# A change to a kernel

A Trainium2 kernel in raw Bass. Each change is traced through the code before it is run; then its result is given, and at the end why.

## The inputs

From the reference program:

~~~python
kernel_name = 'mk_adj_resnorm_d4_adj_256_a24c0c'
~~~

The reference program's inputs, by name, type and shape:

~~~text
x: float32 [4096, 256]
adj: int32 [4096, 4096]
L0_gnn_W: float32 [4, 256, 64]
L0_gnn_a: float32 [4, 128, 1]
L1_gnn_W: float32 [256, 256]
L1_gnn_a1: float32 [64]
L1_gnn_a2: float32 [64]
L2_gnn_W: float32 [256, 256]
L2_gnn_a_src: float32 [256, 1]
L2_gnn_a_dst: float32 [256, 1]
L2_gnn_W_bcdt: float32 [256, 384]
L2_gnn_b_bcdt: float32 [384]
L2_gnn_abp_w: float32 [128, 256]
L2_gnn_abp_b: float32 [256]
L2_gnn_cp_w: float32 [128, 1]
L2_gnn_cp_b: float32 [1]
L2_gnn_W_hz: float32 [256, 1024]
L2_gnn_b_hz: float32 [1024]
L2_gnn_out_w: float32 [512, 256]
L2_gnn_out_b: float32 [256]
L2_gnn_fe1_w: float32 [256, 512]
L2_gnn_fe1_b: float32 [512]
L2_gnn_fe_ln_g: float32 [512]
L2_gnn_fe_ln_b: float32 [512]
L2_gnn_fe2_w: float32 [512, 256]
L2_gnn_fe2_b: float32 [256]
L2_gnn_A: float32 [128]
L2_gnn_D: float32 [1]
L2_gnn_g1_w: float32 [512, 512]
L2_gnn_g1_b: float32 [512]
L2_gnn_g_ln_g: float32 [512]
L2_gnn_g_ln_b: float32 [512]
L2_gnn_g2_w: float32 [512, 256]
L2_gnn_g2_b: float32 [256]
L2_gnn_ln_g: float32 [256]
L2_gnn_ln_b: float32 [256]
L3_gnn_W: float32 [256, 256]
L3_gnn_b: float32 [256]
L3_gnn_a: float32 [256, 1]
~~~

## The kernel

This version passes the check below. Parts that the changes do not touch are left out, as marked.

~~~python
from contextlib import ExitStack
import concourse.bass as bass
from concourse import mybir
ds = bass.ds
ALU = mybir.AluOpType
ACT = mybir.ActivationFunctionType
AX = mybir.AxisListType
RMAX = bass.bass_isa.ReduceOp.max
F32 = mybir.dt.float32
BF16 = mybir.dt.bfloat16
FP8 = mybir.dt.float8e4
U8 = mybir.dt.uint8
U32 = mybir.dt.uint32
I32 = mybir.dt.int32
P = 128
# ... lines 16 to 25 left out
GT = 4
# ... lines 27 to 29 left out
Q = T // BITS
WORDS = GI // 4
ONE = 0x40404040
BIG = 2.0 ** 60
# ... lines 34 to 44 left out
CREDIT = 2
# ... lines 46 to 48 left out
PACKS = 3
PACKING = (T - PACKED_FIRST) // PACKS
def packs_of(at):
    return range(PACKED_FIRST + at * PACKS, PACKED_FIRST + (at + 1) * PACKS) if at < PACKING else ()
def packed_before(at):
    return PACKED_FIRST + min(at, PACKING) * PACKS
# ... lines 55 to 77 left out
        self.sem, self.start, self.local, self.base = sem, 0, 0, 0
# ... lines 79 to 90 left out
def gnn_kernel(nc, A, out, last_layer=3):
    with ExitStack() as ctx:
        def sb(name, shape, dt=F32):
            return ctx.enter_context(nc.sbuf_tensor(name, shape, dt))
        def sem(name):
            return ctx.enter_context(nc.semaphore(name))
        packed = sb("packed", [P, Q, N // 4], U32)
        x = sb("x", [P, T, F])
        hv = sb("hv", [P, T, F + 1])
        h = hv[:, :, 0:F]
        values = sb("values", [P, 2, T, 2 * KW], BF16)
        above = sb("above", [P, 2, Q, GI], FP8)
        rings = sb("rings", [P, CHUNK * 2 * C + 2 * (2 * Q * WORDS)], U32)
        ring = rings[:, CHUNK * 2 * C:].rearrange("p (o s q w) -> p o s q w", o=2, s=2, q=Q)
        edge = rings[:, 0:2 * Q * WORDS].rearrange("p (s q w) -> p s q w", s=2, q=Q)
        pos = ring[:, 0]
        neg = ring[:, 1]
        srow = sb("srow", [P, 2, GI])
        arena = sb("arena", [P, T * F])
        weights = sb("weights", [P, 2, F + 2 * H])
        avec = sb("avec", [P, 2, F])
        bvec = sb("bvec", [P, F])
        scores = sb("scores", [P, 2 * H, T])
        kscores = sb("kscores", [P, H, T])
        kpass = sb("kpass", [P, 2, T])
        emul = sb("emul", [P, 2, H, T])
        cmul = sb("cmul", [P, 2, H, T])
        zrow = sb("zrow", [P, 3, H, T])
        smax = sb("smax", [P, 2, H])
        srcT = sb("srcT", [P, P])
        sums = sb("sums", [P, 2, GT, 2, C])
        quot = sb("quot", [P, 3, GT, C])
        vtmp_pool = sb("vtmp_pool", [P, 2, CHUNK, C])
# ... lines 124 to 131 stand in the diff
        adj_in = arena[:, 0:4096].bitcast(I32).rearrange("p (s n) -> p s n", s=2)
        adj_bf = arena[:, 4096:8192].bitcast(BF16).rearrange("p (t s n) -> p t s n", t=2, s=2)
        packed_bytes = packed[:, :, :].bitcast(U8)
        vroom = values[:, :, :, :].rearrange("p s t c -> p (s t c)").bitcast(F32)
        tiles_room = vroom[:, T * KW:]
        xT = tiles_room[:, 0:QT * F]
        vtmp_dve = tiles_room[:, QT * F:QT * F + CHUNK * 2 * C].rearrange("p (a n c) -> p a n c", a=2, c=C)
        ex = [vroom[:, i * QT * F:(i + 1) * QT * F].rearrange("p (t f) -> p t f", t=QT) for i in range(3)]
        xT = xT.rearrange("p (t k n) -> p t k n", t=QT, k=2)
        class Room:
            def __init__(self, view):
                self.view, self.at = view, 0
            def take(self, *shape):
                n = 1
                for d in shape:
                    n *= d
                piece = self.view[:, self.at:self.at + n]
                self.at += n
                assert self.at <= self.view.shape[1]
                names = "abc"[:len(shape)]
                if len(shape) == 1:
                    return piece
                return piece.rearrange(f"p ({' '.join(names)}) -> p {' '.join(names)}", **dict(zip(names, shape)))
        room = Room(arena[:, :])
        m_fe1, m_fe2 = room.take(2, DI), room.take(4, F)
        m_bdtc, m_abp = room.take(2, 2 * SD + 1), room.take(F)
        m_hz, m_out = room.take(2, 2 * DI), room.take(4, F)
        m_g1 = room.take(4, DI)
# ... lines 160 to 186 left out
        last_room = w2.rearrange("p d n -> p (d n)")
        o_wide = [wide_g, last_room[:, 0:ET * DI].rearrange("p (t c) -> p t c", t=ET)]
        o_T = [wideT, last_room[:, 2 * GI:4 * GI].rearrange("p (b n) -> p b n", b=4)]
        o_tanh = [wide_tanh, last_room[:, 4 * GI:6 * GI].rearrange("p (b n) -> p b n", b=4)]
        o_diff = [diff, x4[:, 0:ET * F].rearrange("p (t f) -> p t f", t=ET)]
        o_base = [base, x4[:, ET * F:2 * ET * F].rearrange("p (t f) -> p t f", t=ET)]
        o_gate = [gate, wide_e[:, 0, :].rearrange("p (t f) -> p t f", t=ET)]
        x3T = [whT, hsT]
        low3 = [henh[:, 0], henh[:, 1]]
        sums3, scores3 = kscores[:, 0, :], kscores[:, 1:2, :]
        ecol = sb("ecol", [P, 64])
        inv2 = sb("inv2", [P, 2, GT])
        b_col, c_neg, c_pos = cmul[:, 0, 0, :], cmul[:, 0, 1, :], cmul[:, 0, 2, :]
        c_abp, c_hz, c_hz_half = ecol[:, 0:2], ecol[:, 2:10], ecol[:, 10:14]
        c_d, c_cp, c_d_twice, c_one = ecol[:, 14:15], ecol[:, 15:16], ecol[:, 28:29], ecol[:, 24:25]
        top_dt, sum_dt, inv_dt, one_c = (ecol[:, i:i + ET] for i in (16, 18, 20, 22))
        ln_full, ln_half = ecol[:, 32:48], ecol[:, 48:64]
        fe_gain, fe_shift, g_gain, g_shift = (ln_half[:, 4 * i:4 * i + 4] for i in range(4))
        bank = [ctx.enter_context(nc.psum_tensor(f"bank{i}", [P, 512], F32)) for i in range(8)]
        ps_a, ps_b, ps_c, ps_d = (bank[i][:, :] for i in (5, 6, 7, 4))
        ps_o1 = [(ps_b, ps_c), (bank[0][:, :], bank[1][:, :])]
        ps_o3 = [(ps_a, ps_c), (bank[0][:, :], bank[1][:, :])]
        ps_o4 = [ps_a, bank[0][:, :]]
        ps_3T, ps_3h = [bank[2][:, :], bank[3][:, :]], [ps_d, ps_b]
        src_dram = [nc.dram_tensor(f"src_dram{l}", [H * T, P], F32)[:, :] for l in range(3)]
        s_x = sem("x_loaded")
        s_w = sem("weights_loaded")
# ... lines 214 to 220 stand in the diff
        s_const = sem("constants_made")
        s_dve = sem("dve_chain")
        s_pool = sem("pool_chain")
        s_elulow = sem("elu_low")
        s_eluadd = sem("elu_added")
        s_eluexp = sem("elu_exp")
        s_var = sem("variance_made")
        s_rstd = sem("rstd_made")
        s_xmade = sem("x_made")
        s_xtps = sem("xt_in_psum")
        s_xt = sem("xt_made")
        s_hps = sem("h_in_psum")
        s_h = sem("h_made")
        s_tanhin = sem("tanh_in_made")
        s_tanh = sem("tanh_made")
        s_srcps = sem("src_in_psum")
        s_src = sem("src_transposed")
        s_srcst = sem("src_stored")
        s_pmax = sem("partition_max")
        s_max = sem("max_made")
        s_shift = sem("shifts_made")
        s_exps = sem("exps_made")
        s_emul = sem("layer3_weights_made")
        s_vfirst = sem("dve_values_made")
        s_vbig, s_vcast, s_vrest = sem("values_multiplied"), sem("values_cast"), sem("values_rest")
        s_vals = sem("values_made")
        s_srow = [sem("srow_loaded0"), sem("srow_loaded1")]
# ... lines 248 to 275 left out
            "gate_in", "gate", "parts", "fused", "var", "rstd", "normed", "x"))
        block = ctx.enter_context(nc.Block())
        SUMS = NG * H + 1
        @block.sync
        def _(sp):
            def load_vector(dst, src):
                sp.dma_start(dst, src.partition_broadcast(P)).then_inc(s_w, 16)
            def load_weights(l):
                if l == 0:
                    for k in range(2):
                        sp.dma_start(weights[:, k, 0:F].rearrange("p (h d) -> p h d", h=H),
                                     A["L0_gnn_W"][:, k * P:(k + 1) * P, :].rearrange("h p d -> p h d"))\
                            .then_inc(s_w, 16)
                    for s in range(2):
                        for hd in range(H):
                            load_vector(avec[:, s, hd * D:(hd + 1) * D], A["L0_gnn_a"][hd, s * D:(s + 1) * D, 0])
                    return
                sp.dma_start(weights[:, :, 0:F], A[f"L{l}_gnn_W"].rearrange("(k p) f -> p k f", p=P))\
                    .then_inc(s_w, 16)
                if l == 1:
                    for s, name in enumerate(("L1_gnn_a1", "L1_gnn_a2")):
                        for hd in range(H):
                            load_vector(avec[:, s, hd * D:(hd + 1) * D], A[name])
                elif l == 2:
                    load_vector(avec[:, 0, :], A["L2_gnn_a_src"][:, 0])
                    load_vector(avec[:, 1, :], A["L2_gnn_a_dst"][:, 0])
                else:
                    load_vector(bvec[:, :], A["L3_gnn_b"])
# ... lines 304 to 310 stand in the diff
                sp.wait_ge(s_src, l + 1)
                sp.dma_start(src_dram[l], srcT[:, :]).then_inc(s_srcst, 16)
                sp.wait_ge(s_srcst, 16 * (l + 1))
                flat = src_dram[l].rearrange("a b -> (a b)")
                def load(slot, grp):
                    sp.dma_start(srow[:, slot, :], flat[ds(grp * GI, GI)].partition_broadcast(P))\
                        .then_inc(s_srow[slot], 16)
                def load_next(gg, slot):
                    sp.wait_ge(s_above, (gg * 2 + (l * H * NG + slot - 1)) * BITS)
                    load(slot, gg * 2 + slot)
                if l == 2:
                    load(0, 0)
                    load(1, 1)
                    for g in range(2, NG):
                        sp.wait_ge(E.relu, (g - 1) * (BITS * Q))
                        load(g % 2, g)
                    return
                load(0, 0)
                load(1, NG * FRONT[1][0] + FRONT[1][1] if l == 0 else 1)
                first = 1
                if l == 0:
                    for at in range(1, len(FRONT) - 1):
                        for t in packs_of(at - 1):
                            if t > PACKED_FIRST:
                                load_adj(t)
                        p, g = FRONT[at + 1]
                        sp.wait_ge(s_above, at * BITS)
                        load((at + 1) % 2, p * NG + g)
                    first = len(FRONT) // 2
                load_weights(l + 1)
                with sp.Fori(first, H * NG // 2) as gg:
                    for slot in range(2):
                        load_next(gg, slot)
            def e_matrices():
                sp.wait_ge(s_packed, T + CREDIT)
                bcdt = A["L2_gnn_W_bcdt"].rearrange("(k p) f -> p k f", p=P)
                sp.dma_start(m_bdtc[:, :, 0:SD], bcdt[:, :, 0:SD]).then_inc(E.weights, 16)
                sp.dma_start(m_bdtc[:, :, SD:2 * SD], bcdt[:, :, 2 * SD:3 * SD]).then_inc(E.weights, 16)
                for name, m in (("fe1_w", m_fe1), ("W_hz", m_hz), ("fe2_w", m_fe2), ("out_w", m_out),
                                ("g1_w", m_g1)):
                    sp.dma_start(m, A[f"L2_gnn_{name}"].rearrange("(k p) f -> p k f", p=P)).then_inc(E.weights, 16)
                sp.dma_start(m_abp, A["L2_gnn_abp_w"]).then_inc(E.weights, 16)
            def e_rows():
                sp.wait_ge(s_unit, (H + H - 1) * UNITS + CREDIT)
                sp.dma_start(m_g2, A["L2_gnn_g2_w"].rearrange("(k p) f -> p k f", p=P)).then_inc(E.weights, 16)
                sp.dma_start(w_c, A["L2_gnn_W_bcdt"].rearrange("(k p) f -> p k f", p=P)[:, :, SD:2 * SD])\
                    .then_inc(E.rows, 16)
                for dst, src in ((row_A, A["L2_gnn_A"]), (row_cp, A["L2_gnn_cp_w"][:, 0]),
# ... lines 359 to 364 left out
                    sp.dma_start(dst, src.partition_broadcast(P)).then_inc(E.rows, 16)
                for name, c in (("abp_b", c_abp), ("b_hz", c_hz), ("fe_ln_g", ln_full[:, 0:4]),
                                ("fe_ln_b", ln_full[:, 4:8]), ("g_ln_g", ln_full[:, 8:12]),
                                ("g_ln_b", ln_full[:, 12:16])):
                    sp.dma_start(c, A[f"L2_gnn_{name}"].rearrange("(c p) -> p c", p=P),
                                 allow_slow_non_contiguous=True).then_inc(E.rows, 16)
            sp.dma_start(x[:, :, :], A["x"].rearrange("(t p) f -> p t f", p=P)).then_inc(s_x, 16)
# ... lines 372 to 374 left out
            for l in range(4):
# ... lines 376 to 379 left out
                if l == 2:
                    sp.wait_ge(s_h, T * 3 + 1)
# ... lines 382 to 384 left out
                if l == 2:
                    sp.wait_ge(s_exps, 3)
                    sp.dma_start(row["ln_b"], A["L2_gnn_ln_b"].partition_broadcast(P)).then_inc(E.last_row, 16)
                    score_rows(2)
                    sp.wait_ge(E.uT, 4 * EG)
# ... lines 390 to 392 left out
            with sp.Fori(0, QUADS) as q:
                sp.wait_ge(s_xmade, q * QT + (T * NORMS[4] + QT))
                sp.dma_start(out[ds(q * (QT * P), QT * P), :].rearrange("(t p) f -> p t f", p=P),
                             x[:, ds(q * QT, QT), :]).then_inc(s_out, 16)
            sp.wait_ge(s_out, 16 * QUADS)
# ... lines 398 to 401 left out
            factor, hd = (emul[:, kind, p:p + 1], p) if l < 3 else (emul[:, 0, 1:2], 2 * p + kind)
            e = factor[:, :, ds(j0, n)].rearrange("p a n -> p n a")
            part = [values[:, slot, ds(j0, n), kind * KW + i * C:kind * KW + (i + 1) * C] for i in range(PARTS)]
            eng.tensor_copy(big[:, :, D:C], e)
            eng.tensor_tensor(big[:, :, 0:D], h[:, ds(j0, n), hd * D:(hd + 1) * D],
                              e.to_broadcast([P, n, D]), ALU.mult).then_inc(chain.sem, 1)
            eng.wait_ge(chain.sem, chain.next())
            eng.nop(nofuse=True)
            eng.tensor_copy(part[0], big).then_inc(chain.sem, 1)
            eng.wait_ge(chain.sem, chain.next())
            eng.nop(nofuse=True)
            eng.tensor_tensor(rest, big, part[0], ALU.subtract).then_inc(chain.sem, 1)
            eng.wait_ge(chain.sem, chain.next())
            eng.nop(nofuse=True)
            eng.tensor_copy(part[1], rest).then_inc(chain.sem, 1)
            eng.wait_ge(chain.sem, chain.next())
            eng.nop(nofuse=True)
            return eng.tensor_tensor(part[2], rest, part[1], ALU.subtract)
        VALUE_LINKS = 4
        def first_tiles(l, u):
            out = []
            for kind, vtmp in enumerate((vtmp_dve, vtmp_pool)):
                j = slice(u * CHUNK, (u + 1) * CHUNK)
                factor, hd = (emul[:, kind, 0:1, j], 0) if l < 3 else (emul[:, 0, 1:2, j], kind)
                part = [values[:, 0, j, kind * KW + i * C:kind * KW + (i + 1) * C] for i in range(PARTS)]
                out.append((vtmp, factor.rearrange("p a n -> p n a"), h[:, j, hd * D:(hd + 1) * D], part))
            return out
        @block.gpsimd
# ... lines 430 to 435 stand in the diff
            pool.wait_ge(s_pool, chain.next())
            pool.affine_select(out=ident[:, :], in_=ident[:, :], compare_op=ALU.not_equal, fill=1.0,
                               base=0, pattern=[[-1, P]], channel_multiplier=1).then_inc(s_pool, 1)
            pool.wait_ge(s_pool, chain.next())
            pool.memset(minus_half, -0.5).then_inc(s_pool, 1)
            pool.wait_ge(s_pool, chain.next())
            for k in range(BITS):
                last = pool.tensor_scalar(powers[:, k, :], ident[:, :], float(2 ** k), None, ALU.mult)
            last.then_inc(s_const, 1)
            chain.settle()
            def make_rstd(l, q, st=lnst):
                pool.wait_ge(s_var, q + (NORMS[l] * QUADS + 1))
                pool.nop(nofuse=True)
                pool.tensor_scalar(st[:, :, 8:9], st[:, :, 7:8], EPS, None, ALU.add).then_inc(s_pool, 1)
                pool.wait_ge(s_pool, chain.next())
                pool.tensor_tensor(st[:, :, 9:10], st[:, :, 8:9],
                                   minus_half.unsqueeze(2).to_broadcast([P, QT, 1]), ALU.pow)\
                    .then_inc(s_rstd, 1)
            def rstd_of_quads(l):
                for q in range(1, QUADS):
                    make_rstd(l, q, lnst2[:, q % 2])
                chain.settle()
            def global_max(l):
                n = H if l < 2 else 1
                pool.wait_ge(s_pmax, l + 1)
                pool.partition_all_reduce(smax[:, 1, 0:n], smax[:, 0, 0:n], P, RMAX).then_inc(s_max, 1)
            def quotient(l, p, g, par, at=None):
                at = p * NG + g if at is None else at
                pool.wait_ge(s_quot, at + (TURN[l] * H * NG + CREDIT))
# ... lines 465 to 502 left out
            def front():
# ... lines 504 to 508 left out
                pool.wait_ge(s_unit, (NG + 1) * BITS + CREDIT)
# ... lines 510 to 516 left out
            def attention(l):
# ... lines 518 to 522 left out
                for p in range(2 if l == 0 else 0, PASSES[l] - (l == 3)):
# ... lines 524 to 535 left out
                    pool.wait_ge(s_unit, p * UNITS + (CREDIT + TURN[l] * H * UNITS))
# ... lines 537 to 648 left out
        def _(act):
# ... lines 650 to 659 left out
            def elu_exp(q):
                act.wait_ge(s_quot, H * NG - NG + CREDIT + q + 1)
                if q >= 3:
                    act.wait_ge(s_eluadd, q - 2)
                act.activation(ex[q % 3], h[:, q * QT:(q + 1) * QT, :], ACT.Relu, scale=-1.0).then_inc(s_elulow, 1)
                act.wait_ge(s_elulow, q + 1)
                act.activation(ex[q % 3], ex[q % 3], ACT.Exp, scale=-1.0).then_inc(s_eluexp, 1)
            def stats(l):
# ... lines 668 to 672 left out
                if l == 2:
                    act.activation(b_col, emul[:, 0, 0, :], ACT.Exp)
                    act.activation(emul[:, 1, 0, :], emul[:, 0, 0, :], ACT.Exp, scale=SLOPES[2]).then_inc(s_exps, 1)
                elif l < 3:
                    act.activation(e[:, 1], e[:, 0], ACT.Exp, scale=SLOPES[l])
                    act.activation(e[:, 0], e[:, 0], ACT.Exp)
                    act.activation(c, c, ACT.Exp).then_inc(s_exps, 1)
                else:
                    act.activation(emul[:, 0, 0, :], emul[:, 0, 0, :], ACT.Exp).then_inc(s_exps, 1)
            def first_cast(l, u, i):
                for kind, (vtmp, _, _, part) in enumerate(first_tiles(l, u)):
                    act.wait_ge((s_vbig, s_vrest)[i], first_values_before(l) + 2 * u + kind + 1)
                    act.activation(part[i], vtmp[:, i], ACT.Copy).then_inc(s_vcast, 1)
                    yield
            def group(l, p, gg, par, first=False, at=None):
                if at is None:
                    sides, rows = gg * (2 * BITS) + (p * UNITS + par * BITS), gg * 16 + p * (NG // 2) * 16
                else:
                    sides, rows = at * BITS, at // 2 * 16
                def above_of(k, qs):
                    if qs[0] == 0:
                        act.wait_ge(s_sides, sides + (l * H * UNITS + k - 1 + CREDIT))
                        if not first:
                            act.nop(nofuse=True)
                    for q in qs:
                        last = act.activation(above[:, k % 2, q, :], srow[:, par, :], ACT.Relu, scale=BIG,
                                              bias=kpass[:, p % 2, k * Q + q:k * Q + q + 1], saturate=False)
                    if qs[-1] == Q - 1:
                        last.then_inc(s_above, 1)
                def row_there():
                    act.wait_ge(s_srow[par], rows + (l * H * NG // 2 + 1) * 16)
                if not first:
                    row_there()
# ... lines 706 to 711 stand in the diff
                    if k > 0:
                        above_of(k, range(Q))
                    next(one)
                    if k > 0:
                        above_of(k + 1, (0,))
                    next(one)
                    if k > 0:
                        above_of(k + 1, (1,))
                    next(two)
                    next(two)
                    if k > 0:
                        above_of(k + 1, (2, 3))
                    else:
# ... lines 725 to 730 stand in the diff
            def attention(l):
                scores_of(l, 0)
                if l == 0:
                    scores_of(0, 1)
                    for at, (p, g) in enumerate(FRONT):
                        group(0, p, None, at % 2, first=(at == 0), at=at)
                else:
                    for par in range(2):
                        group(l, 0, 0, par, first=(par == 0))
                    with act.Fori(1, NG // 2) as gg:
                        for par in range(2):
                            group(l, 0, gg, par)
                for p in range(1, H):
                    if l > 0 or p > 1:
                        scores_of(l, p)
                    with act.Fori(1 if l == 0 and p == 1 else 0, NG // 2) as gg:
                        for par in range(2):
                            group(l, p, gg, par)
            def first_casts3():
                for u in range(BITS // 2):
                    for i in range(2):
                        for _ in first_cast(3, u, i):
                            pass
            def row_exp(g):
                act.wait_ge(E.shifted, g + 1)
                act.activation(srow[:, g % 2, :], srow[:, g % 2, :], ACT.Exp, scale=B2 / 2).then_inc(E.rowexp, 1)
            def relu(m):
# ... lines 758 to 764 left out
                act.activation(w2[:, m % DEPTH, :], srow[:, g % 2, :], ACT.Relu, scale=b_col[:, jt:jt + 1],
                               bias=c_neg[:, jt:jt + 1]).then_inc(E.relu, 1)
# ... lines 767 to 778 left out
            def dense2():
                act.wait_ge(E.ready, 1)
                def gates(i, b):
# ... lines 782 to 785 left out
                    act.activation(uT[:, b, :], ps[:, 0:EI], ACT.Identity, bias=c_hz[:, b:b + 1])
                    act.activation(z_part[:, b % 2, :], ps[:, EI:2 * EI], ACT.Identity, bias=c_hz[:, 4 + b:5 + b])
                    act.activation(z_tanh[:, b % 2, :], ps[:, EI:2 * EI], ACT.Tanh, scale=0.5,
                                   bias=c_hz_half[:, b:b + 1]).then_inc(E.z, 1)
                def linear(half, ps, gain, shift, lin, tanh, made):
                    for b in (2 * half, 2 * half + 1):
                        src = ps[:, (b % 2) * EI:(b % 2 + 1) * EI]
                        act.activation(lin[:, b, :], src, ACT.Identity, scale=gain[:, b:b + 1],
                                       bias=shift[:, b:b + 1])
                        last = act.activation(tanh[:, b, :], src, ACT.Tanh, scale=gain[:, b:b + 1],
                                              bias=shift[:, b:b + 1])
                    last.then_inc(made, 1)
                def scale_rows(g):
                    act.wait_ge(E.inv, g + 1)
                    for it in range(GT):
                        tile = attn[:, g % 2, it, 0:F]
                        last = act.activation(tile, tile, ACT.Copy, scale=inv2[:, g % 2, it:it + 1])
# ... lines 803 to 814 left out
                def gate_tanh(j):
                    tile = o_gate[j // (EG - 1)]
                    act.wait_ge(E.gate_in, j + 1)
                    act.activation(tile, tile, ACT.Tanh, scale=0.5).then_inc(E.gate, 1)
# ... lines 819 to 834 left out
                for i in range(EG):
                    old, j, g = 2 <= i, i - 2, i // 2
                    for slot in range(SLOTS):
# ... lines 838 to 847 left out
                        if slot == 4:
                            for t in range(ET):
                                act.wait_ge(E.top, i * ET + t + 1)
                                act.activation(dt_exp[:, t, :], bdt[:, t, SD:2 * SD], ACT.Exp,
                                               bias=top_dt[:, t:t + 1], accum_out=sum_dt[:, t:t + 1])\
# ... lines 853 to 879 left out
                        if slot == 15:
                            if i % 2 == 1:
                                copy_bank(g, 2)
                            for b in (2, 3):
                                gates(i, b)
                copy_bank(NG - 1, GT - 1)
                scale_rows(NG - 1)
                copy_xT(0)
                copy_xT(1)
                comb(EG - 2)
                comb(EG - 1)
                copy_h(0)
                tanh3(0)
                act.wait_ge(E.e_silu, EG * 2)
                g_linear(EG - 2)
                copy_h(1)
                copy_xT(2)
                copy_xT(3)
                tanh3(1)
                gate_tanh(EG - 2)
                g_linear(EG - 1)
                for r in (2, 3):
                    copy_h(r)
                    tanh3(r)
                    copy_xT(r + 2)
                gate_tanh(EG - 1)
                for r in range(4, EG):
                    copy_h(r)
# ... lines 908 to 913 stand in the diff
                if l == 1:
                    for q in range(3):
# ... lines 916 to 921 stand in the diff
                        copy_quad_h(l, q)
                stats(l)
                if l < 2:
                    attention(l)
                elif l == 3:
                    first_casts3()
            if last_layer == 2:
                dense2()
            if last_layer == 0:
                for q in range(QUADS):
                    elu_exp(q)
        @block.tensor
        def _(pe):
            def dense(l, q):
                for half in range(2):
                    for i in (2 * half, 2 * half + 1):
                        if l > 0:
                            pe.wait_ge(s_xmade, q * QT + (NORMS[l] * T + i + 1))
                        for k in range(2):
                            last = pe.transpose(bank[half][:, (i % 2 * 2 + k) * P:(i % 2 * 2 + k + 1) * P],
                                                x[:, q * QT + i, k * P:(k + 1) * P], ident[:, :])
                    last.then_inc(s_xtps, 1)
                pe.wait_ge(s_h, q * QT + (l * T + 1))
                width = F + 2 * H
                for i in range(QT):
                    pe.wait_ge(s_xt, q * 2 + (l * 2 * QUADS + i // 2 + 1))
                    for k in range(2):
                        last = pe.matmul(bank[2 + i][:, 0:width], xT[:, i, k, :], weights[:, k, 0:width],
# ... lines 950 to 956 stand in the diff
                        last = pe.matmul(bank[b][:, q * P:(q + 1) * P], adj_bf[:, t % 2, half, j * P:(j + 1) * P],
                                         powers[:, k, :], start=(k == 0 and q == 0),
                                         stop=(k == BITS - 1 and q == Q - 1), skip_group_check=True)
                last.then_inc(s_packmm, 1)
            def pack(t):
                pe.wait_ge(s_packed, t + 1)
                for half in range(2):
                    pack_half(t, half, 6 + t % 2)
            def src_rows(l):
                pe.wait_ge(s_h, T * (l + 1) + 1)
                pe.transpose(bank[4][:, 0:P], scores[:, 0:H, :].rearrange("p h t -> p (h t)"), ident[:, :])\
                    .then_inc(s_srcps, 1)
            def group(l, slot, par, at, packs=(), first=False):
                for k in range(BITS):
                    if first and k % 2 == 0:
                        pe.wait_ge(s_vfirst, first_values_before(l) + k + 2)
                    pe.wait_ge(s_sides, at * BITS + (TURN[l] * H * UNITS + k + 1 + CREDIT))
                    pe.nop(nofuse=True)
                    for q in range(Q):
                        v = values[:, slot, k * Q + q, :]
                        start, final = (k == 0 and q == 0), (k == BITS - 1 and q == Q - 1)
                        for it in range(GT):
                            acc = bank[GT * par + it]
                            rows = slice(it * P, (it + 1) * P)
                            if l < 3:
                                pe.matmul(acc[:, 0:KW], pos[:, k % 2, q, :].bitcast(FP8)[:, rows], v[:, 0:KW],
                                          start=start, stop=final, skip_group_check=True)
                                last = pe.matmul(acc[:, KW:2 * KW], neg[:, k % 2, q, :].bitcast(FP8)[:, rows],
# ... lines 985 to 989 left out
                    if 1 <= k <= 2 * len(packs):
                        n, half = divmod(k - 1, 2)
                        if half == 0:
                            if at == 0:
                                pe.wait_ge(s_src, 1)
                                pe.wait_ge(s_packed, PACKED_FIRST + CREDIT)
                            else:
                                pe.wait_ge(s_banksum, PACKS * (at - 1) + n + 1)
# ... lines 998 to 1011 left out
            def attention(l):
                if l == 0:
                    for at, (p, g) in enumerate(FRONT):
# ... lines 1015 to 1017 left out
                        if at > 0:
                            pe.wait_ge(s_packed, packed_before(at) + CREDIT)
                        group(0, p, at % 2, at, packs_of(at), first=(at == 0))
# ... lines 1021 to 1214 left out
            pe.wait_ge(s_const, 2)
            pe.wait_ge(s_x, 16)
            for i, signal in enumerate((s_unit, s_unit, s_packmm, s_packmm, s_xtps)):
# ... lines 1218 to 1220 left out
                    dense2()
                if l < 3:
                    pe.wait_ge(s_wfix, l + 1)
                    for q in range(QUADS):
                        dense(l, q)
                        if l == 0:
                            pack(q)
                if l < 3:
                    src_rows(l)
                if l != 2:
                    attention(l)
            if last_layer == 2:
                dense2()
        @block.vector
        def _(dve):
            chain = Chain(s_dve)
            def fold_weights(l, n):
                k, side = divmod(n, 2)
                col = F + side * H
                dve.wait_ge(s_w, loaded_weights[l])
                if n > 0:
                    dve.wait_ge(s_fold, 7 * l + 2 * n)
                dve.tensor_tensor(prod, weights[:, k, 0:F], avec[:, side, :], ALU.mult).then_inc(s_fold, 1)
                dve.wait_ge(s_fold, 7 * l + 2 * n + 1)
                if l < 2:
                    last = dve.tensor_reduce(weights[:, k, col:col + H], prod.rearrange("p (h d) -> p h d", h=H),
                                             AX.X, ALU.add)
# ... lines 1248 to 1259 stand in the diff
                                bank[b][:, :].rearrange("p (q n) -> p q n", q=Q)).then_inc(s_packed, 1)
            def add_to_x(l, q):
                xq, hq = (m[:, q * QT:(q + 1) * QT, :] for m in (x, h))
                dve.wait_ge(s_quot, l * H * NG - NG + CREDIT + q + 1)
                if l == 1:
                    dve.wait_ge(s_eluexp, q + 1)
                    dve.scalar_tensor_tensor(out=ex[q % 3], in0=ex[q % 3], scalar=-1.0, in1=hq, op0=ALU.add,
                                             op1=ALU.max).then_inc(s_dve, 1)
                    dve.wait_ge(s_dve, chain.next())
                    dve.tensor_tensor(xq, xq, ex[q % 3], ALU.add).then_inc(s_eluadd, 1)
                    dve.wait_ge(s_eluadd, q + 1)
                else:
                    dve.tensor_tensor(xq, xq, hq, ALU.add).then_inc(s_dve, 1)
                    dve.wait_ge(s_dve, chain.next())
            def quad_stats(l, q):
                st = lnst2[:, q % 2]
                for i in range(QT):
                    last = dve.bn_stats(st[:, i, 0:6], x[:, q * QT + i, :])
                last.then_inc(s_dve, 1)
                dve.wait_ge(s_dve, chain.next())
                for i in range(QT):
                    last = dve.bn_aggr(st[:, i, 6:8], st[:, i, 0:6])
                last.then_inc(s_var, 1)
            def normalize(l, q):
                st = lnst2[:, q % 2]
                dve.wait_ge(s_rstd, q + (NORMS[l] * QUADS + 1))
                for i in range(QT):
# ... lines 1287 to 1372 left out
            def stats(l):
# ... lines 1374 to 1400 left out
                dve.tensor_scalar(kscores[:, :, :], dst, BIG, None, ALU.mult).then_inc(s_shift, 1)
# ... lines 1402 to 1406 left out
            def banks_ready(l, count):
                dve.wait_ge(s_unit, count * BITS + (TURN[l] * H * UNITS + CREDIT))
                dve.wait_ge(s_quot, count + (TURN[l] * H * NG + CREDIT - 2))
# ... lines 1410 to 1415 left out
            def output_norm(q, k):
                xq, hq = (m[:, ds(q * QT, QT), :] for m in (x, h))
                if k == 2:
                    dve.wait_ge(s_quot, q + (2 * H * NG + (PASSES[3] - 1) * NG + 1 + CREDIT))
# ... lines 1420 to 1438 left out
            def group(l, g, gg, par, banks_before, norm=None, first=False, front=None, fold=None):
                if norm is None:
# ... lines 1441 to 1443 left out
                for k in range(BITS):
# ... lines 1445 to 1447 left out
                    if front is None:
# ... lines 1449 to 1451 left out
                    if front is not None and g > 0 and packs_of(g - 1) and k == 0:
                        store_packed(packs_of(g - 1)[PACKS - 1], GT * par + PACKS - 1)
                        dve.wait_ge(s_packed, packed_before(g) + CREDIT)
# ... lines 1455 to 1458 left out
                    if l == 3:
                        dve.wait_ge(s_unit, unit - 1 + CREDIT)
                        dve.tensor_scalar(edge[:, r], words, shift[0], ONE, shift[1], ALU.bitwise_and)\
                            .then_inc(s_sides, 1)
                        if first and k % 2 == 0:
                            first_rests(l, k // 2)
                        if first and k % 2 == 1:
                            first_lasts(l, k // 2)
                    else:
                        dve.tensor_scalar(edge[:, r], words, shift[0], ONE, shift[1], ALU.bitwise_and)\
                            .then_inc(s_dve, 1)
                        if first and k % 2 == 0:
                            first_rests(l, k // 2)
                        dve.wait_ge(s_dve, chain.next())
                        dve.wait_ge(s_above, unit + 1)
                        dve.wait_ge(s_unit, unit - 1 + CREDIT)
                        dve.tensor_tensor(pos[:, r], edge[:, r], above[:, r].bitcast(U32), ALU.bitwise_and)\
                            .then_inc(s_dve, 1)
                        if first and k % 2 == 0:
                            first_lasts(l, k // 2)
                        dve.wait_ge(s_dve, chain.next())
                        dve.tensor_tensor(neg[:, r], edge[:, r], pos[:, r], ALU.bitwise_xor).then_inc(s_sides, 1)
                    if 1 <= k <= GT and banks_before is not None:
                        if k == 1:
                            banks_ready(l, g)
                        summed = sum_parts(l, banks_before, 1 - par, k - 1)
                        if k == GT:
                            summed.then_inc(s_sums, 1)
# ... lines 1487 to 1494 stand in the diff
                        fold_weights(fold, k - GT)
                    if norm is not None:
                        output_norm(norm, k)
            def one_pass(l, p, first=0):
                with dve.Fori(first, NG // 2) as gg:
                    for par in range(2):
                        group(l, p * NG + gg * 2 + par, gg, par, 1 - par)
            def attention(l):
                if l == 0:
                    for at, (p, g) in enumerate(FRONT):
                        group(0, at, None, at % 2, 1 - at % 2 if at else None, first=(at == 0), front=g,
                              fold=1 if at == len(FRONT) - 1 else None)
                    one_pass(0, 1, 1)
                    with dve.Fori(2, H) as p:
                        one_pass(0, p)
                    chain.leave(H * NG)
                    return
                group(l, 0, 0, 0, None, first=True)
                group(l, 1, 0, 1, 0, fold=2 if l == 1 else None)
                one_pass(l, 0, 1)
                if l < 3:
                    with dve.Fori(1, H) as p:
                        one_pass(l, p)
                    chain.leave(H * NG)
                    return
                last_pass = (PASSES[3] - 1) * NG
                for par in range(2):
# ... lines 1522 to 1531 left out
            def dense2():
# ... lines 1533 to 1538 left out
                def wide_in(n, ps_made, ps, tile, bias, added, st, signal):
                    dve.wait_ge(ps_made, n + 1)
                    dve.tensor_tensor(tile, ps, row[bias], ALU.add).then_inc(added, 1)
# ... lines 1542 to 1730 left out
                tanh_scores(5)
                x_norm(EG - 2)
                tanh_in(6)
                fused_norm(EG - 1)
                tanh_scores(6)
                for r in (7, 8):
                    tanh_in(r)
                    tanh_scores(r)
                x_stats(EG - 1)
                tanh_in(9)
                x_norm(EG - 1)
                tanh_scores(9)
                for r in range(10, EG):
                    tanh_in(r)
                    tanh_scores(r)
                chain.settle()
            for i, signal in enumerate((s_sides, s_sides, s_h, s_packed, s_packed)):
                dve.memset(credits[:, 3 + i:4 + i], 0.0).then_inc(signal, 1)
            for it in range(GT):
                dve.memset(bank[it][:, :], 0.0)
                last = dve.memset(bank[GT + it][:, :], 0.0)
            last.then_inc(s_const, 1)
            dve.memset(credits[:, 2:3], 0.0).then_inc(s_sums, 1)
            for l in range(last_layer + 1):
                if l == 3:
                    dense2()
                if l == 0:
                    for n in range(4):
# ... lines 1759 to 1766 stand in the diff
                    between(l)
                if l == 2:
                    stats2()
                else:
                    stats(l)
                    attention(l)
            if last_layer == 2:
                dense2()
            if last_layer < 2:
                between(last_layer + 1)
def kernel(**inputs):
    import numpy as _np
    import concourse.bacc as _bacc
    from concourse import mybir as _mybir
    from concourse.bass_utils import run_bass_kernel_spmd as _run
    nc = _bacc.Bacc("TRN2", target_bir_lowering=False, num_devices=1)
    arrays, args = {}, {}
    for name, a in inputs.items():
        a = _np.ascontiguousarray(a)
        arrays[f"in_{name}_dram"] = a
        args[name] = nc.dram_tensor(f"in_{name}_dram", a.shape, _mybir.dt.from_np(a.dtype),
                                    kind="ExternalInput").ap()
    out = nc.dram_tensor("out_0_dram", (N, F), F32, kind="ExternalOutput").ap()
    gnn_kernel(nc, args, out)
    r = _run(nc, [arrays], core_ids=[0])
    return r.results[0]["out_0_dram"]
~~~

## The check

Each version is built for the chip and then run in the instruction-level simulator with its race detector on. The run must end, and the outputs must be finite and agree with the reference within bounds. A version can fail by a data race, a semaphore race, a deadlock, NaN or inf, wrong values, a read of memory that it has not written, or a refusal by the build. The simulator fills memory that was never written with NaN and refuses most reads of bytes that still belong to an earlier tile.

## Change 1, to the kernel above

~~~diff
--- before.py
+++ after.py
@@ -124,8 +124,9 @@
         prod = zrow[:, :, :, :].rearrange("p a h t -> p (a h t)")[:, 0:F]
         lnst2 = sb("lnst", [P, 2, QT, 16])
         lnst = lnst2[:, 0]
-        exponents = sb("exponents", [P, 1 + GT])
+        exponents = sb("exponents", [P, 2 + GT])
         minus_half, minus_one = exponents[:, 0:1], exponents[:, 1:1 + GT].unsqueeze(2)
+        minus_big = exponents[:, 1 + GT:2 + GT]
         credits = sb("credits", [P, 16])
         ident = sb("ident", [P, P])
         powers = sb("powers", [P, BITS, P], BF16)
@@ -214,7 +215,7 @@
         s_wfix = sem("weights_fixed")
         s_fold = sem("weights_times_a")
         s_adj = [sem("adj_loaded0"), sem("adj_loaded1")]
-        s_adjbf = sem("adj_is_bf16")
+        s_adjbf = [sem("adj_is_bf16_0"), sem("adj_is_bf16_1")]
         s_packmm = sem("pack_matmul")
         s_packed = sem("packed_stored")
         s_banksum = sem("bank_summed")
@@ -304,7 +305,7 @@
             def load_adj(t):
                 for half in range(2):
                     if t > 0:
-                        sp.wait_ge(s_adjbf, t * 2 + (half - 1))
+                        sp.wait_ge(s_adjbf[half], t)
                     sp.dma_start(adj_in[:, half, :], A["adj"][ds(t * P, P), half * 2048:(half + 1) * 2048])\
                         .then_inc(s_adj[half], 16)
             def score_rows(l):
@@ -430,6 +431,7 @@
         def _(pool):
             chain = Chain(s_pool)
             pool.memset(exponents[:, 1:1 + GT], -1.0)
+            pool.memset(minus_big, -BIG / 2)
             for i, signal in enumerate((s_quot, s_quot)):
                 pool.memset(credits[:, 12 + i:13 + i], 0.0).then_inc(signal, 1)
             pool.memset(ident[:, :], 0.0).then_inc(s_pool, 1)
@@ -706,6 +708,8 @@
                     act.nop(nofuse=True)
                     for k in range(BITS):
                         above_of(k, range(Q))
+                        if at is not None and k in range(1, 2 * len(packs_of(at)), 2):
+                            convert(packs_of(at)[k // 2])
                     return
                 for k in range(0, BITS, 2):
                     one, two = (first_cast(l, k // 2, i) for i in range(2))
@@ -725,6 +729,14 @@
                         row_there()
                         above_of(k, range(Q))
                         above_of(k + 1, range(Q))
+                    if at is not None and k < 2 * len(packs_of(at)):
+                        convert(packs_of(at)[k // 2])
+            def convert(t):
+                act.wait_ge(s_adj[1], (t + 1) * 16)
+                if t >= 2:
+                    act.wait_ge(s_packmm, t * 2 - 2 + CREDIT)
+                act.activation(adj_bf[:, t % 2, 1, :], adj_in[:, 1, :], ACT.Sigmoid, scale=BIG,
+                               bias=minus_big).then_inc(s_adjbf[1], 1)
             def scores_of(l, p):
                 act.activation(kpass[:, p % 2, :], kscores[:, p, :], ACT.Copy).then_inc(s_kpass, 1)
                 act.wait_ge(s_kpass, p + (l * H + 1))
@@ -908,6 +920,7 @@
                     if r + 2 < EG:
                         copy_xT(r + 2)
                     tanh3(r)
+            act.wait_ge(s_const, 2)
             for l in range(last_layer + 1):
                 if l == 3:
                     dense2()
@@ -916,6 +929,8 @@
                         elu_exp(q)
                 if l < 3:
                     for q in range(QUADS):
+                        if l == 0:
+                            convert(q)
                         copy_quad_xT(l, q)
                         if l == 1 and q + 3 < QUADS:
                             elu_exp(q + 3)
@@ -950,7 +965,7 @@
                                          start=(k == 0), stop=(k == 1))
                     last.then_inc(s_hps, 1)
             def pack_half(t, half, b):
-                pe.wait_ge(s_adjbf, t * 2 + half + 1)
+                pe.wait_ge(s_adjbf[half], t + 1)
                 for k in range(half * (BITS // 2), (half + 1) * (BITS // 2)):
                     for q in range(Q):
                         j = k * Q + q - half * (T // 2)
@@ -1248,12 +1263,12 @@
                 else:
                     last = dve.tensor_reduce(weights[:, k, col:col + 1], prod, AX.X, ALU.add)
                 last.then_inc(s_fold if n < 3 else s_wfix, 1)
-            def convert(t, half):
-                dve.wait_ge(s_adj[half], (t + 1) * 16)
+            def convert(t):
+                dve.wait_ge(s_adj[0], (t + 1) * 16)
                 if t >= 2:
-                    dve.wait_ge(s_packmm, t * 2 + half - 3 + CREDIT)
-                dve.tensor_scalar(adj_bf[:, t % 2, half, :], adj_in[:, half, :], 0, None, ALU.is_gt)\
-                    .then_inc(s_adjbf, 1)
+                    dve.wait_ge(s_packmm, t * 2 - 3 + CREDIT)
+                dve.tensor_scalar(adj_bf[:, t % 2, 0, :], adj_in[:, 0, :], 0, None, ALU.is_gt)\
+                    .then_inc(s_adjbf[0], 1)
             def store_packed(t, b):
                 dve.wait_ge(s_packmm, t * 2 + (2 + CREDIT))
                 dve.tensor_copy(packed_bytes[:, :, t * P:(t + 1) * P],
@@ -1487,8 +1502,8 @@
                         elif front is not None and packs_of(g):
                             summed.then_inc(s_banksum, 1)
                     if front is not None and packs_of(g):
-                        if k < 2 * PACKS:
-                            convert(packs_of(g)[k // 2], k % 2)
+                        if k in range(0, 2 * PACKS, 2):
+                            convert(packs_of(g)[k // 2])
                         if k in (4, 6):
                             store_packed(packs_of(g)[k // 2 - 2], GT * (1 - par) + k // 2 - 2)
                     if fold is not None and k >= GT:
@@ -1759,8 +1774,7 @@
                         fold_weights(0, n)
                     for t in range(PACKED_FIRST + 1):
                         if t < PACKED_FIRST:
-                            for half in range(2):
-                                convert(t, half)
+                            convert(t)
                         if t > 0:
                             store_packed(t - 1, 6 + (t - 1) % 2)
                 elif l < 3:
~~~

### Trace

1. The diff, hunk by hunk.
 - `exponents` grows from 1+GT to 2+GT columns; `minus_big` is the last column.
 - `s_adjbf` becomes two semaphores, one per half.
 - `load_adj` waits `s_adjbf[half] >= t`.
 - Pool writes `minus_big` with `-BIG / 2`.
 - In groups with packs, ACT `group` calls `convert` after k = 1, 3, 5, or in the first group after k = 0, 2, 4. ACT `convert(t)` fills `adj_bf[:, t % 2, 1, :]` from `adj_in[:, 1, :]` by Sigmoid.
 - ACT waits `s_const >= 2` before its layers and calls `convert(q)` in the layer-0 quad loop.
 - `pack_half` waits `s_adjbf[half] >= t + 1`.
 - DVE `convert(t)` handles half 0 only. It is called at k = 0, 2, 4 of the front groups and once per tile in the dense phase.

2. Who writes `minus_big` before its first read? `pool.memset(minus_big, -BIG / 2)` is second in Pool's stream. Pool later issues `last.then_inc(s_const, 1)`. Each Q7 core takes instructions in order, and each core owns its own partitions, so completion of that later instruction on all cores covers the memset. DVE gives the other increment (`last.then_inc(s_const, 1)` after the bank memsets), so 2 needs both. ACT's `act.wait_ge(s_const, 2)` stands before the first `convert`. No view overlaps: `minus_one` ends at column 1+GT, where `minus_big` starts. Closed.

3. Does Sigmoid give the same values as `is_gt 0`? For adj = 0 the argument is -2^59, giving 0. For adj = 1 it is 2^60 - 2^59 = 2^59, giving 1. Larger positive integers also saturate at 1, and negative ones at 0. Both results are exact in bf16. Scale and bias are finite in fp32. The Trainium skill's ScalarE table page describes a saturation cubic on each side, so for Sigmoid large arguments likely stay finite. An evaluation as 1/(1+exp(-x)) also gives 0 and 1, even where exp overflows. Operands are SBUF on both sides and the bias is a [P,1] fp32 column, the same form as `kpass`. Int32 input is converted to fp32. Sigmoid is an available function, and the skill's ScalarE page says a back-end pass places the table load it needs. Closed, with the simulator's formula as a small residual.

4. Counts on `s_adjbf`. Only DVE increments [0] and only ACT increments [1], once per tile in tile order. PE for tile t waits t+1, so `convert(t)` of that half is done. SP for tile t waits t, so `convert(t-1)` has finished reading `adj_in[:, half]`. At t = 8 SP waits for 8, which are the eight conversions 0..7. Only one load per half is in flight, so `s_adj[1] >= (t + 1) * 16` cannot be met by another DMA's increments. Closed.

5. Reuse of `adj_bf`. PE adds one `s_packmm` per half, half 0 then half 1, with CREDIT = 2 initial credits. The last reader of slot t%2 half 0 is increment 2(t-2)+1 = 2t-3; DVE waits 2t-3+CREDIT. For half 1 it is 2t-2; ACT waits `t * 2 - 2 + CREDIT`. At t = 2 these are 3 and 4; at t = 31, 61 and 62. They agree. The halves are disjoint bytes, so DVE and ACT may write together.

6. Is every tile converted once on ACT? The views give N = 4096, T = 32, and groups of 512 rows. `pack(q)` on PE runs over QUADS and DVE converts t < PACKED_FIRST. These sets had to match already, so `convert(q)` on ACT covers the same tiles, 0..7 with T/QT = 8. PACKING is then 8 with three tiles per front group. At at = 0 the loop gives k = 0, 2, 4, so indices 0, 1, 2. At at > 0, `range(1, 6, 2)` gives k//2 = 0, 1, 2. DVE's `range(0, 6, 2)` gives the same. Empty `packs_of` gives an empty range or `k < 0`. In later passes `at` is None. Closed.

7. Can the dense phase hang? ACT at q: convert(q), then xT, then h. convert(q) needs adj q and pack(q-2). PE reaches pack(q-2) after dense(q-2), which needs xT(q-2) and earlier h copies, all issued by ACT before convert(q). DVE convert(t) needs load t half 0. SP reaches it after issuing load t-1 half 1, which needs ACT convert(t-2). pack(t) needs `s_packed >= t + 1`, meaning stores through t-2. DVE issues store t-2 after convert(t-1), which does not need pack(t). At q = 0 ACT needs only load 0. Load 1 waiting for conversion 0 already existed on the DVE side. SP's setup lines are left out, but the DVE performs its weight folds before convert(0), so the weights cannot be queued behind load 1. Closed.

8. Can the first front group hang? ACT converts 8 after its k = 0 block, needing pack(6), which belongs to the dense phase. It converts 9 after k = 2, needing load 9; SP issues that at at = 1 once `s_adjbf[1] >= 9`, met by convert(8). It converts 10 after k = 4, needing pack 8 half 1. PE does that at k = 2, needing sides and values for k = 2; ACT's above(2) and casts for u = 1 came before. DVE at k = 4 converts 10 half 0, which needs SP past load 9 half 1, already released by ACT's convert(8). Closed.

9. A middle group, at = 1, tiles 11, 12, 13. SP issues load 11 after `s_above >= 8`, that is after ACT finished group 0. ACT converts 11 after above(1), 12 after above(3), 13 after above(5). PE packs halves of 11 at k = 1, 2; 12 at k = 3, 4; 13 at k = 5, 6. ACT's convert(13) needs pack 11 half 1 at PE k = 2, fed by above(2) and convert(11). ACT's convert(12) needs pack 10 half 1, done at k = 6 of the previous group. DVE's `store_packed` of 11 at k = 4 needs PE k = 2; of 12 at k = 6 needs PE k = 4, fed by ACT's convert(12). above(5) needs only sides through k = 3. Sides k needs PE unit k-2, which never reaches a pack whose conversion lies behind that same above. `s_banksum` n+1 comes from DVE at k = n+1 in the same group, behind ACT's above(n+1), which ACT issues before its conversion at k = 2n+1. No cycle.

10. Last group with packs, at = 7: tile 31 is loaded in SP's at = 8 iteration, which the loop to len(FRONT)-2 includes. Group 0 covers pass 0 and two groups of pass 1 (`one_pass(0, 1, 1)`), so there are ten front entries. SP's at = 7 wait `s_above >= 56` is met before ACT enters group 7. Correction of wording: it is FRONT as a whole, not group 0, that covers those ten entries. Closed.

11. Later reuse of the arena. `e_matrices` waits `s_packed >= T + CREDIT`. That follows the last store, both `s_packmm` increments, and hence ACT's last write and read. Ordered transitively. PSUM banks and pack order are untouched.

12. Scope and space: ACT's `convert` is defined in the same function before any call executes. SBUF grows by 4 bytes per partition, and semaphores by one.

13. Weighing: the riskiest access is ACT's Sigmoid write of `adj_bf[:, t % 2, 1, :]` over a slot PE read two tiles earlier. `act.wait_ge(s_packmm, t * 2 - 2 + CREDIT)` closes it. Wait cycles were followed through the dense, first, middle and last groups without finding one. What remains is the evaluation of Sigmoid at ±2^59 and unseen lines. The forecast is a pass.

Verdict before the run: it passes the check (chance of passing: 85 in 100).

### Result

The version passed the check. It also gave the right result on a Trainium2 chip.

## Why change 1 passed

A near version failed with a data race:

~~~text
RaceCondition: Single-core race (core 0)
READ(exponents) without proper synchronization with prior op WRITE(exponents) which is Pool instruction #6, but this READ is only synchronized with Pool instructions through #4.
Prior Instruction I-371 :  PL Memset out=[dt.float32@exponents_set+5:[[6, 128], [1, 1]]] mode=Const constant=3707764736 
Current Instruction I-4640 : ACT Activation wait:S[adj_loaded1]>=16 out=[dt.bfloat16@arena_set+10240:[[16384, 128], [1, 2048]]] in=[dt.int32@arena_set+2048:[[8192, 128], [1, 2048]], dt.float32@exponents_set+5:[[6, 128], [1, 1]], 1152921504606847000, 0] func=ActivationFunctionType.Sigmoid  update:S[adj_is_bf16_1]++1
~~~

From that version to this one:

~~~diff
--- before.py
+++ after.py
@@ -921,4 +921,5 @@
                         copy_xT(r + 2)
                     tanh3(r)
+            act.wait_ge(s_const, 2)
             for l in range(last_layer + 1):
                 if l == 3:
~~~

The place most easily broken is the cross-engine read of `minus_big`. Pool writes it with `pool.memset(minus_big, -BIG / 2)`, and ACT's first `convert(0)` reads it as bias. Inside `convert`, `act.wait_ge(s_adj[1], (t + 1) * 16)` orders ACT behind a DMA only. For t < 2 there is no `s_packmm` wait either.

The added `act.wait_ge(s_const, 2)` closes this. One increment comes from Pool's last `powers` operation, issued after the memset, and one from DVE's bank memsets, so the value 2 needs both.

The near version lacks exactly that line. Its message names the pair: the Pool memset I-371 (#6), constant 3707764736, which is -2^59, and the Sigmoid I-4640, waiting only `S[adj_loaded1]>=16` and ordered with Pool through #4. The deciding rule, that the reader must be synchronized with the writer's instructions through the write, comes from the message. The Trainium skill's overview agrees: engines synchronize only through semaphores.

The split `s_adjbf` pair and the two `s_packmm` thresholds keep the rest right: at t = 2 DVE waits for 3 and ACT for 4, each covering the PE read of its own half. Whether the near version would give wrong results on a chip was not run.

The trace in hindsight. The forecast was right. Step 2 decided it: it found the writer of `minus_big`, both increments of `s_const`, and ACT's wait ahead of the first `convert`, the very line the near version lacks. Recounted: thresholds 3 and 4 at t = 2, 61 and 62 at t = 31; tile 31 belongs to the group at = 7 and is loaded in SP's iteration at = 8. Step 7 inferred the order of the weight loads from DVE's folds because the SP lines are left out; step 6 inferred T, QUADS and PACKED_FIRST without their definitions. The result settles the doubt about Sigmoid at ±2^59, in the simulator and, by its own run, on the chip.

To carry over. When work moves to another engine and gains a constant operand made by a third, check that the new reader waits on a semaphore that shows that constant's write complete; here a wait for the data's DMA did not order it.
